# A change to a kernel

A Trainium2 kernel in raw Bass for eight cores. Each change is traced through the code before it is run; then its result is given, and at the end why.

## The inputs

From the reference program:

~~~python
kernel_name = 'mk_prb_d1_jaxref_1024_a71427'
def setup_inputs(seed: int = 0):
    np.random.seed(seed)
    _w = jnp.asarray
    def _L0_attn_setup():
        import jax, jax.numpy as jnp
        import numpy as np
        H = 1024
        NH = 16
        HD = H // NH
        key = jax.random.key(seed)
        ks = jax.random.split(key, 9)
        s = 0.02
        return {'hidden_states': jax.random.normal(ks[0], (2, 2048, H), dtype=jnp.float32), 'Wq': jax.random.normal(ks[1], (H, H), dtype=jnp.float32) * s, 'bq': jnp.zeros((H,), dtype=jnp.float32), 'Wk': jax.random.normal(ks[2], (H, H), dtype=jnp.float32) * s, 'bk': jnp.zeros((H,), dtype=jnp.float32), 'Wv': jax.random.normal(ks[3], (H, H), dtype=jnp.float32) * s, 'bv': jnp.zeros((H,), dtype=jnp.float32), 'Wo': jax.random.normal(ks[4], (H, H), dtype=jnp.float32) * s, 'bo': jnp.zeros((H,), dtype=jnp.float32)}
    _L0_attn_in = _L0_attn_setup()
    def _L0_ffn_setup():
        import jax, jax.numpy as jnp
        import numpy as np
        B, N, D = (4, 2048, 1024)
        SPARSITY = 0.01
        key = jax.random.key(seed)
        k1, k2, k3 = jax.random.split(key, 3)
        x = jax.random.normal(k1, (B, N, D), dtype=jnp.float32)
        spatial = jax.random.normal(k2, (D, D), dtype=jnp.float32) * 0.02
        freq = jnp.fft.fft(spatial, axis=-1)
        k = int(D * SPARSITY)
        mag = jnp.abs(freq)
        kth = jax.lax.top_k(mag, k)[0][:, -1:]
        w_sparse = jnp.where(mag >= kth, freq, 0.0 + 0j)
        bias = jax.random.normal(k3, (D,), dtype=jnp.float32) * 0.01
        return {'x': x, 'w_freq_real': jnp.real(w_sparse).astype(jnp.float32), 'w_freq_imag': jnp.imag(w_sparse).astype(jnp.float32), 'bias': bias}
    _L0_ffn_in = _L0_ffn_setup()
    _d = {
        "L0_attn_hidden_states": _L0_attn_in["hidden_states"],
        "L0_attn_Wq": _L0_attn_in["Wq"],
        "L0_attn_bq": _L0_attn_in["bq"],
        "L0_attn_Wk": _L0_attn_in["Wk"],
        "L0_attn_bk": _L0_attn_in["bk"],
        "L0_attn_Wv": _L0_attn_in["Wv"],
        "L0_attn_bv": _L0_attn_in["bv"],
        "L0_attn_Wo": _L0_attn_in["Wo"],
        "L0_attn_bo": _L0_attn_in["bo"],
        "L0_ffn_w_freq_real": _L0_ffn_in["w_freq_real"],
        "L0_ffn_w_freq_imag": _L0_ffn_in["w_freq_imag"],
        "L0_ffn_bias": _L0_ffn_in["bias"],
    }
    _x0 = _d["L0_attn_hidden_states"]
    _d["L0_attn_hidden_states"] = jax.random.normal(jax.random.fold_in(jax.random.key(seed), 1), (8, 4096, 1024), dtype=_x0.dtype)
    del _x0
    return _d
~~~

## The kernel

This version passes the check below. Parts that the changes do not touch are left out, as marked.

~~~python
import contextlib
import numpy as np
import concourse.bass as bass
import concourse.mybir as mybir
from concourse.bass_utils import run_bass_kernel_spmd
F32 = mybir.dt.float32
F16 = mybir.dt.float16
AF = mybir.ActivationFunctionType
ALU = mybir.AluOpType
T = 4096
D = 1024
NPAIR = 8
NG = 64
NST = 16
NSTEP = NG * NST
NTT = T // 128
NP = 5
LN64 = float(np.log(64.0))
SLOTS_A_PHASE = 6.7
SLOTS_FIRST = 7.4
FEW_ADDED = 14
NBIG = 24
BIG_FROM = 124
Z_SLOTS = 5.0
OVERDRAW = 2.7
ONE_PASS = 2
NROW = 192 - 8 * ONE_PASS
CHORE_A_PHASE = 1.2
NXH = 6
AHEAD = 4
NXT = 7
FIRST_F = 20
EARLY_Q = (56, 57, 58, 59)
def pair_of(g):
    return g // 8
def added(g):
    return FEW_ADDED if g < 16 else NST
def d1_kinds(cp):
    return [("D1", cp + 2 * c, a) for a in range(8) for c in range(2)]
def d2_kinds(r):
    return [("D2", r, b, pp) for b in range(2) for pp in range(2)]
class Plan:
    def __init__(self):
        self.jobs = []
        self.head = []
        self.slots = []
        self.done = []
        self.chores = []
        self.chore_ord = {}
        self.z_at = {}
        self.tail = []
        self.fil_ord = {}
        self.con_ord = {}
        self.key_ord = {}
        self.where = {}
        self.bank = {}
        self.before = {}
        self.holder = [None] * 7
        self._build()
    @staticmethod
    def n_slots(kind):
        return {"V": 16, "F": 9, "D1": 4, "D2": 8, "O1": 6, "O2": 2, "OF": 8}.get(kind[0], 8)
    def all_of(self, kind):
        return self.n_slots(kind) * self.cost(kind)
    @staticmethod
    def cost(kind):
        return 0.5 if kind[0] in ("V", "D2") else 1.0
    def _begin(self, kind, bank=0):
        self.jobs.append(kind)
        j = len(self.jobs) - 1
        self.where[kind] = j
        self.bank[j] = bank
        self.before[j] = self.holder[bank]
        self.holder[bank] = j
        return j
    def _end(self, j):
        if self.jobs[j][0] != "Z":
            self.fil_ord[j] = len(self.fil_ord)
        if self.jobs[j][0] == "K" and self.jobs[j][1] == 0:
            self.key_ord[j] = len(self.key_ord)
        else:
            self.con_ord[j] = len(self.con_ord)
    def _build(self):
# ... lines 84 to 95 left out
        todo = []
        dft = []
        for cp in range(2):
# ... lines 99 to 103 left out
        back = dft + [("V", 1, b) for b in range(16)]
# ... lines 105 to 108 left out
        first = []
        ended_at, chore_at = {}, {}
        now, at, credit, time = None, 0, 0.0, 0.0
        self.last_on_s2 = self.holder[1]
        def job_ready(kind, s):
            if kind[0] == "D1":
                cp = kind[1] % 2
                return chore_at.get(("U", cp, kind[2], 5 if cp else 3), s) < s - 2
            if kind[0] == "D2":
                return chore_at.get(("W", kind[1], 9), s) < s - 3
            if kind[0][0] == "O":
                need = [("Q", 56), ("Q", 57), ("V", 3, 15), ("K", 7, 1), ("F", 15)]
                return all(ended_at.get(k, s) < s - 10 for k in need)
            if kind[0] == "Q" and kind[1] in EARLY_Q:
                return ended_at.get(("V", 3, 15), s) < s
            return True
        def chore_ready(c, s):
            if c[0] == "U":
                if c[2] >= 2:
                    need = [("D1", c[1], c[2] - 2), ("D1", c[1] + 2, c[2] - 2)]
                else:
                    need = d1_kinds(0)[-4:] if c[1] else []
                n = 8 * c[1] + c[2]
                if n >= 9 and ended_at.get(("D2", 2, 1, 1), s) > s - 4:
                    return False
                if n >= 2 and chore_at.get(("U", *divmod(n - 2, 8), 1), s) > s - 4:
                    return False
            else:
                need = d1_kinds(c[1] % 2)
                if c[1] >= 2:
                    need = need + d2_kinds(c[1] - 2)
                elif c[1] == 1:
                    need = need + d2_kinds(2)
            return all(ended_at.get(k, s) < s for k in need)
        for s in range(NSTEP):
            g, d = divmod(s, NST)
            p, qs = divmod(g, 8)
            if d == 0:
                if g == 48:
                    first += [("K", 7, 0), ("K", 7, 1)] + [("Q", i) for i in EARLY_Q]
                    back += [("O1", i) for i in range(8 * ONE_PASS, 64)]
# ... lines 150 to 154 left out
                    first.append(("Q", g + 2))
                if p < 6 or (p == 6 and qs >= 2):
                    first.append(("K", p + 1, qs))
            if p == 7 and qs >= 1 and d == 4:
                back += [("OF" if qs - 1 < ONE_PASS else "O2", 8 * (qs - 1) + i) for i in range(8)]
            mine, here, ended = [], [], []
            if s >= NST and s % 2 == 0:
                a_phase = SLOTS_FIRST if s < 256 else SLOTS_A_PHASE
                credit = min(credit + a_phase, a_phase)
                time = min(time + CHORE_A_PHASE, 2.0)
            while todo and chore_ready(todo[0], s) and time > 0.0:
                c = todo.pop(0)
                time -= 0.7 if c[0] == "W" and c[2] < 6 else 0.42
                chore_at[c] = s
                self.chore_ord[c] = len(self.chore_ord)
                mine.append(c)
            if s >= NST and d == 2:
                assert now is None
                credit -= Z_SLOTS if g <= 16 else 2.5
                self.z_at[s] = self._begin(("Z", g - 1))
                self._end(self.z_at[s])
            elif s >= NST and (s % 2 == 0 or now is None and p == 7 and not first
                               and back and back[0][0] == "O2"):
                if now is None:
                    pick = next((q for q in (first, back) if q and job_ready(q[0], s)
                                 and (d or self.all_of(q[0]) <= credit + OVERDRAW)), None)
                    if pick is not None:
                        now, at = self._begin(pick.pop(0)), 0
                if now is not None:
                    kind = self.jobs[now]
                    n = self.n_slots(kind) - at
                    if d and n * self.cost(kind) > credit + OVERDRAW:
                        n = min(n, (self.n_slots(kind) + 1) // 2)
                    here = [(now, at + i) for i in range(n)]
                    credit -= n * self.cost(kind)
                    at += n
                    if at == self.n_slots(kind):
                        self._end(now)
                        ended.append(now)
                        ended_at[kind] = s
                        now = None
            self.chores.append(mine)
            self.slots.append(here)
            self.done.append(ended)
        assert not todo
        assert now is None or self.jobs[now][0][0] == "O"
        self.open_at_end = (now, at)
# ... lines 202 to 204 left out
        for kind in back:
# ... lines 206 to 215 left out
        self.ended_at = ended_at
# ... lines 217 to 221 left out
            for a, b in zip(parts, parts[1:]):
                assert self.row_of[(a, r)] + NXH <= self.row_of[(b, r)]
        for g in range(2, NG):
            assert ended_at[("Q", g)] < NST * g - 2
        for p in range(1, 8):
            assert ended_at[("K", p, 7)] < 8 * NST * p - 2
        for v in range(1, 4):
            for i in range(16):
                assert ended_at[("V", v, i)] < 16 * NST * v + i - 2
def build_nc():
    plan = Plan()
    jobs = plan.jobs
    nc = bass.Bass("TRN2", target_bir_lowering=False, dynamic_dma_scratch_size=8192)
    x_d = nc.dram_tensor("x", [T, D], F32, kind="ExternalInput").ap()
    wq_d = nc.dram_tensor("wq", [128, 8, 1024], F32, kind="ExternalInput").ap()
    wk_d = nc.dram_tensor("wk", [128, 8, 1024], F32, kind="ExternalInput").ap()
    wv_d = nc.dram_tensor("wv", [128, 4, 2048], F32, kind="ExternalInput").ap()
    wo_d = nc.dram_tensor("wo", [128, 8, 1024], F32, kind="ExternalInput").ap()
    bqk_d = nc.dram_tensor("bqkT", [128, 16], F32, kind="ExternalInput").ap()
    bo_d = nc.dram_tensor("bo_row", [1, D], F32, kind="ExternalInput").ap()
    fb_d = nc.dram_tensor("fb_row", [1, D], F32, kind="ExternalInput").ap()
    bv_d = nc.dram_tensor("bv_row", [4, 512], F32, kind="ExternalInput").ap()
    wr_d = nc.dram_tensor("wr", [128, 8, 1024], F32, kind="ExternalInput").ap()
    wi_d = nc.dram_tensor("wi", [128, 8, 1024], F32, kind="ExternalInput").ap()
    tw_d = nc.dram_tensor("twid", [128, 6144], F16, kind="ExternalInput").ap()
    ident_d = nc.dram_tensor("ident", [128, 128], F16, kind="ExternalInput").ap()
    eb_d = nc.dram_tensor("eb", [128, 128], F16, kind="ExternalInput").ap()
    one_d = nc.dram_tensor("ones", [128, 64], F16, kind="ExternalInput").ap()
    out_d = nc.dram_tensor("out", [T, D], F32, kind="ExternalOutput").ap()
    part_d = nc.dram_tensor("part_scr", [64, 128, 512], F32, kind="Internal").ap()
    def sb(name, cols, dt=F16):
        return nc.alloc_sbuf_tensor(name, [128, cols], dt).ap()
    XNT = sb("xnt", 8 * T)
    SL = sb("slots", 9 * 4096)
    KB = sb("kbuf", 2 * 4096)
    QB = sb("qbuf", 3 * 512)
    PB = sb("pbuf", NP * 2048)
    PSB = sb("psum_p", 2 * 2048)
    WKB = sb("wkb", 2 * 1024)
    WQB = sb("wqb", 2 * 1024)
    WVB = sb("wvb", 2048)
    XH = sb("xh", NXH * 512, F32)
    RT = sb("rt", 512, F32)
    POS = sb("po_copy", 512, F32)
    R16 = sb("r16", 16, F32)
    BVB = sb("bvb", 512)
    BZ = sb("bz", 1024)
    EB = sb("ebt", 128)
    ID = sb("identt", 128)
    ONE = sb("onest", 64)
    BQK = sb("bqkt", 16, F32)
    ST = sb("st", 2 * 12, F32)
    MV = sb("mv", 8 * 2, F32)
    LNV = sb("lnv", 8, F32)
    RSTD = sb("rstd", 8, F32)
    NMR = sb("nmr", 8, F32)
    EPSB = sb("epsb", 1, F32)
    def slot(i):
        return SL[:, i * 4096:(i + 1) * 4096]
    def ot(p):
        return slot(8 if p == 0 else p - 1)
    def pbuf(s):
        return PB[:, (s % NP) * 2048:(s % NP + 1) * 2048]
    def psb(g):
        return PSB[:, (g % 2) * 2048:(g % 2 + 1) * 2048]
    def qbuf(g):
        if g == 63:
            return WVB[:, 0:512]
        if g in EARLY_Q:
            return WVB[:, (g - EARLY_Q[0]) * 512:(g - EARLY_Q[0] + 1) * 512]
        return QB[:, (g % 3) * 512:(g % 3 + 1) * 512]
    def kbuf(p):
        return KB[:, (p % 2) * 4096:(p % 2 + 1) * 4096]
    def row_at(n):
        if n < BIG_FROM:
            return n % NXH, n // NXH
        return NXH + (n - BIG_FROM) % NBIG, (n - BIG_FROM) // NBIG
# ... lines 299 to 304 left out
    def xh(n):
        return XH[:, (n % NXH) * 512:(n % NXH + 1) * 512]
    MM = SL[:, 6 * 4096:8 * 4096]
    GB = SL[:, 2 * 4096:4 * 4096]
    TMP = SL[:, 4 * 4096:4 * 4096 + 2048]
    TW = SL[:, 4 * 4096 + 2048:6 * 4096]
    WB = [WVB, TMP]
    xh16 = XH.bitcast(F16)
    EO = [xh16[:, i * 512:(i + 1) * 512] for i in range(2)]
    UB = xh16[:, 1024:3072]
    x_a = SL[:, 2 * 4096:5 * 4096 + 2048].bitcast(F32)
    XT = [x_a[:, i * 1024:(i + 1) * 1024] for i in range(NXT)]
    XN = [SL[:, 5 * 4096 + 2048 + i * 1024:5 * 4096 + 3072 + i * 1024] for i in range(2)]
    def ub(c, a):
        return UB[:, ((a % 2) * 2 + c) * 512:((a % 2) * 2 + c + 1) * 512]
    def tw(r, cc):
        return TW[:, (2 * r + cc) * 768:(2 * r + cc + 1) * 768]
    def gq(c, q):
        return GB[:, c * 4096 + q * 1024:c * 4096 + (q + 1) * 1024]
    def vq(c, rho):
        return {0: gq(c, 0), 1: TMP[:, 0:1024], 2: gq(c, 1), 3: TMP[:, 1024:2048]}[rho]
    def part(ap, m):
        return ap.rearrange("p (c m k) -> p m c k", c=2, m=2)[:, m]
    ps = [nc.alloc_psum_tensor(f"pS{i}", [128, 1024], F32).ap() for i in range(3)]
    po = nc.alloc_psum_tensor("pO", [128, 512], F32).ap()
    pf = [nc.alloc_psum_tensor("pF", [128, 512], F32).ap(),
          ps[2][:, 512:1024], ps[2][:, 0:512], ps[0][:, 0:512], ps[0][:, 512:1024],
          ps[1][:, 0:512], ps[1][:, 512:1024]]
    ptr = ps[2][:, 0:512].bitcast(F16)
    def sbuf_of(u):
        return u % 2 if u < 2 * NST else (u - 2 * NST + 2) % 3
    def last_user(u):
        return next(w for w in range(u - 1, -1, -1) if sbuf_of(w) == sbuf_of(u))
    with contextlib.ExitStack() as stack:
        def sem(name):
            return stack.enter_context(nc.semaphore(name))
# ... lines 341 to 346 left out
        s_wv = sem("wv_in")
# ... lines 348 to 362 left out
        s_sc = sem("scores")
        s_ex = sem("exps")
        s_pv = sem("pv")
        s_add = sem("adds")
        s_z = sem("sums")
        s_nrm = sem("norm")
        s_poc = sem("po_copied")
        s_fil = sem("filler")
        s_con2 = sem("consumed")
        blk = stack.enter_context(nc.Block())
        def wait_normed(eng, t):
            if t % 2:
                eng.wait_ge(s_xo, t // 2 + 1)
            else:
                eng.wait_ge(s_xn, t // 2 + 1)
        def wait_consumed(eng, j):
            if j in plan.key_ord:
                eng.wait_ge(s_key, plan.key_ord[j] + 1)
            else:
                eng.wait_ge(s_con2, plan.con_ord[j] + 1)
        def adds_at(s):
            g, d = divmod(s, NST)
            return sum(added(i) - 1 for i in range(g)) + min(max(d, 1), added(g) - 1)
        @blk.tensor
        def _(te):
            def transposes(t):
                wait_normed(te, t)
                if t >= 1:
                    te.wait_ge(s_xt, t)
                for j in range(8):
                    at = 512 * (j % 2) + j // 2
                    last = te.transpose(ptr[:, j * 128:(j + 1) * 128],
                                        XN[t % 2][:, at:at + 509:4], ID)
                last.then_inc(s_tp, 1)
# ... lines 397 to 467 left out
            def scores(u):
                g, kc = divmod(u, 32)
                p = pair_of(g)
                if kc == 0:
                    te.wait_ge(s_con2, plan.con_ord[plan.where[("Q", g)]] + 1)
                    if g % 8 == 0 and g > 0:
                        te.wait_ge(s_con2, plan.con_ord[plan.where[("K", p, 7)]] + 1)
                if g == 0 and kc % 4 == 0:
                    wait_consumed(te, plan.where[("K", 0, kc // 4)])
                if u == 2 * NST:
                    te.wait_ge(s_xt, NTT)
                    wait_consumed(te, plan.last_on_s2)
                elif u >= 2:
                    te.wait_ge(s_ex, last_user(u) + 1)
                k, q, b = kbuf(p), qbuf(g), ps[sbuf_of(u)]
                te.matmul(b[:, 0:512], k[0:64, kc * 128:(kc + 1) * 128], q[0:64, :],
                          start=True, stop=True)
                te.matmul(b[:, 512:1024], k[64:128, kc * 128:(kc + 1) * 128], q[64:128, :],
                          start=True, stop=True, tile_position=(64, 0)).then_inc(s_sc, 1)
            def values(u):
                g, kc = divmod(u, 32)
                p = pair_of(g)
                te.wait_ge(s_ex, u + 1)
                if kc == 0 and g >= 1:
                    te.wait_ge(s_poc, g)
                if g % 16 == 0 and kc % 2 == 0:
                    te.wait_ge(s_con2, plan.con_ord[plan.where[("V", p // 2, kc // 2)]] + 1)
                v, b = slot(p)[:, kc * 128:(kc + 1) * 128], po
                e = pbuf(u // 2)[:, (u % 2) * 1024:(u % 2 + 1) * 1024]
                te.matmul(b[0:64, :], v[:, 0:64], e[:, 0:512], start=(kc == 0), stop=(kc == 31),
                          skip_group_check=True)
                mm = te.matmul(b[64:128, :], v[:, 64:128], e[:, 512:1024], start=(kc == 0),
                               stop=(kc == 31), tile_position=(0, 64), skip_group_check=True)
                if u % 2 == 1:
                    mm.then_inc(s_pv, 1)
            def sums(j):
                g = jobs[j][1]
                b = pf[plan.bank[j]]
                wait_consumed(te, plan.before[j])
                te.wait_ge(s_add, adds_at(NST * g + NST - 1))
                te.wait_ge(s_ex, 2 * NST * (g + 1))
                parts = [psb(g)] + [pbuf(NST * g + d) for d in range(added(g), NST)]
                last = 2 * len(parts) - 1
                for n in range(2 * len(parts)):
                    e = parts[n // 2][:, (n % 2) * 1024:(n % 2 + 1) * 1024]
                    te.matmul(b[0:64, :], ONE, e[:, 0:512], start=(n == 0), stop=(n == last),
                              skip_group_check=True)
                    mm = te.matmul(b[64:128, :], ONE, e[:, 512:1024], start=(n == 0),
                                   stop=(n == last), tile_position=(0, 64), skip_group_check=True)
                mm.then_inc(s_z, 1)
            def step(s):
                scores(2 * s)
                scores(2 * s + 1)
                if s % 2:
                    for u in range(2 * s - 6, 2 * s - 2):
                        values(u)
                elif s in plan.z_at:
                    sums(plan.z_at[s])
                for j, i in plan.slots[s]:
                    filler(j, i)
            te.wait_ge(s_id, 16)
            for t in range(NTT):
                transposes(t)
# ... lines 531 to 558 left out
            for i in range(16):
                filler(vb, i)
            scores(31)
            for s in range(NST, NSTEP):
                step(s)
            now, at = plan.open_at_end
            for j in plan.tail:
                for i in range(at if j == now else 0, plan.n_slots(jobs[j])):
                    filler(j, i)
            for u in range(2 * NSTEP - 4, 2 * NSTEP):
                values(u)
            sums(plan.z_last)
            for j in plan.last:
# ... lines 572 to 574 left out
        def _(sc):
            sc.dma_start(out=ID, in_=ident_d).then_inc(s_id, 16)
            sc.dma_start(out=EB, in_=eb_d).then_inc(s_con, 16)
            sc.dma_start(out=ONE, in_=one_d).then_inc(s_con, 16)
            sc.dma_start(out=BQK, in_=bqk_d).then_inc(s_con, 16)
            def rstd(t):
                c = t % 8
                sc.wait_ge(s_st, 3 * (t + 2))
                sc.activation(LNV[:, c:c + 2], MV[:, 2 * c + 1:2 * c + 4:2], AF.Ln,
                              bias=EPSB).then_inc(s_rs, 1)
                sc.wait_ge(s_rs, t + 1)
                if t >= 8:
                    wait_normed(sc, t - 8)
                    wait_normed(sc, t - 7)
                sc.activation(RSTD[:, c:c + 2], LNV[:, c:c + 2], AF.Exp,
                              scale=-0.5).then_inc(s_rs, 1)
            def normed(t):
                c = t % 8
                sc.wait_ge(s_nm, t // 2 + 1)
                if t >= 2:
                    sc.wait_ge(s_tp, t - 1)
                sc.activation(XN[t % 2], XT[t % NXT], AF.Identity, bias=NMR[:, c:c + 1],
                              scale=RSTD[:, c:c + 1]).then_inc(s_xo, 1)
            def first_keys(b):
                j = plan.where[("K", 0, b)]
                if b == 0:
                    sc.wait_ge(s_con, 3 * 16)
                sc.wait_ge(s_fil, plan.fil_ord[j] + 1)
                sc.activation(kbuf(0)[:, b * 512:(b + 1) * 512], pf[plan.bank[j]], AF.Identity,
                              bias=BQK[:, 8:9]).then_inc(s_key, 1)
            def exps(u):
                s = u // 2
                if u % 2 == 0 and s >= NP:
                    sc.wait_ge(s_pv, s - NP + 1)
                    if (s - NP) % NST < added((s - NP) // NST):
                        sc.wait_ge(s_add, adds_at(s - NP))
                    else:
                        sc.wait_ge(s_z, (s - NP) // NST + 1)
                sc.wait_ge(s_sc, u + 1)
                sc.activation(pbuf(s)[:, (u % 2) * 1024:(u % 2 + 1) * 1024], ps[sbuf_of(u)], AF.Exp,
                              bias=-LN64, scale=0.125).then_inc(s_ex, 1)
            sc.wait_ge(s_ms, 2)
            rstd(0)
            for t in range(NTT + 4):
                if t >= 5 and t % 4 == 1:
                    first_keys(t // 4 - 1)
                if t % 2 == 0 and t < NTT:
                    normed(t + 1)
                if t < NTT:
                    sc.wait_ge(s_tp, t + 1)
                    sc.activation(XNT.rearrange("p (j t) -> p j t", j=8)[:, :, t * 128:(t + 1) * 128],
                                  ptr.rearrange("p (j t) -> p j t", j=8),
                                  AF.Copy).then_inc(s_xt, 1)
                if t >= 6:
                    exps(t - 6)
                if t % 2 == 0 and t + 2 < NTT:
                    rstd(t + 2)
            for u in range(30, 2 * NSTEP):
                exps(u)
        @blk.vector
        def _(v):
            v.memset(BZ, 0.0).then_inc(s_ms, 1)
            v.memset(EPSB, 1e-5).then_inc(s_ms, 1)
            def stats(t):
                x, c = XT[t % NXT], t % 8
                v.wait_ge(s_x[t % NXT], (t // NXT + 1) * 16)
                o = ST[:, (t % 2) * 12:(t % 2 + 1) * 12]
                v.bn_stats(o[:, 0:6], x[:, 0:512]).then_inc(s_st, 1)
                v.bn_stats(o[:, 6:12], x[:, 512:1024]).then_inc(s_st, 1)
                v.wait_ge(s_st, 3 * t + 2)
                if t >= 8:
                    wait_normed(v, t - 8)
                v.bn_aggr(MV[:, 2 * c:2 * c + 2], o).then_inc(s_st, 1)
            def consume(j):
                kind, b = jobs[j], pf[plan.bank[j]]
                v.wait_ge(s_fil, plan.fil_ord[j] + 1)
                if kind[0] == "K":
                    p, tb = kind[1:]
                    op = v.tensor_scalar(kbuf(p)[:, tb * 512:(tb + 1) * 512], b,
                                         BQK[:, 8 + p:9 + p], None, ALU.add)
                elif kind[0] == "Q":
                    p = kind[1] // 8
                    op = v.tensor_scalar(qbuf(kind[1]), b, BQK[:, p:p + 1], None, ALU.add)
                elif kind[0] == "V":
                    g2, tt = kind[1:]
                    dst = SL[:, 2 * g2 * 4096:(2 * g2 + 2) * 4096].rearrange(
                        "p (r k c) -> p k r c", r=2, k=32)[:, 2 * tt:2 * tt + 2]
                    op = v.tensor_tensor(dst, b.rearrange("p (k r c) -> p k r c", k=2, r=2),
                                         BVB.rearrange("p (k r c) -> p k r c", k=2, r=2), ALU.add)
                elif kind[0] == "D1":
                    r, a = kind[1:]
                    q, cc = divmod(a, 2)
                    op = v.tensor_copy(gq(r // 2, q)[:, cc * 512:(cc + 1) * 512], b)
                elif kind[0] == "D2":
                    r, nb, pp = kind[1:]
                    jm = 2 * r + nb
                    dst = MM[:, jm * 1024:(jm + 1) * 1024].rearrange(
                        "p (k r) -> p r k", r=4)[:, 2 * pp:2 * pp + 2]
                    op = v.tensor_scalar_mul(dst, b.rearrange("p (r k) -> p r k", r=2), 1.0 / D)
                else:
                    n = plan.row_of[kind]
                    b_at, use = row_at(n)
                    v.wait_ge(s_hl[b_at], (use + 1) * 16)
                    op = v.tensor_tensor(row_buf(n), b, row_buf(n), ALU.add)
                op.then_inc(s_con2, 1)
            def chore(c):
                n = plan.chore_ord[c]
                if n >= 1:
                    v.wait_ge(s_dft, n)
                if c[0] == "U":
                    cp, a, i = c[1:]
                    n = 8 * cp + a
                    ws = WB[n % 2].rearrange("p (m q c) -> p m q c", m=2, q=4)
                    if i == 0:
                        v.wait_ge(s_w[n % 2], 32 * (n // 2 + 1))
                    if i < 2:
                        if i == 0 and (cp or a >= 2):
                            prev = ("D1", cp + 2, a - 2) if a >= 2 else ("D1", 2, 6 + a)
                            v.wait_ge(s_fil, plan.fil_ord[plan.where[prev]] + 1)
                        op = v.tensor_tensor(EO[i].rearrange("p (m c) -> p m c", m=2),
                                             ws[:, :, i], ws[:, :, i + 2],
                                             ALU.subtract if cp else ALU.add)
                    elif cp == 0:
                        op = v.tensor_tensor(ub(i - 2, a), EO[0], EO[1],
                                             ALU.subtract if i == 3 else ALU.add)
                    else:
                        k, m = divmod(i - 2, 2)
                        op = v.tensor_tensor(ub(k, a)[:, m * 256:(m + 1) * 256],
                                             EO[0][:, m * 256:(m + 1) * 256],
                                             EO[1][:, (1 - m) * 256:(2 - m) * 256],
                                             ALU.add if k == m else ALU.subtract)
                else:
                    r, i = c[1:]
                    k = r // 2
                    t0, t1 = TMP[:, 0:1024], TMP[:, 1024:2048]
                    if i == 0 and r:
                        prev = ("D2", {2: 0, 1: 2, 3: 1}[r], 1, 1)
                        v.wait_ge(s_fil, plan.fil_ord[plan.where[prev]] + 1)
                    if i == 0:
                        v.wait_ge(s_con2, plan.con_ord[plan.where[("D1", r % 2 + 2, 7)]] + 1)
                    if i < 4:
                        lo, hi = gq(k, i // 2), gq(k, i // 2 + 2)
                        op = v.tensor_tensor(hi if i % 2 else (t1 if i else t0), lo, hi,
                                             ALU.subtract if i % 2 else ALU.add)
                    elif i < 6:
                        op = v.tensor_tensor(gq(k, i - 4), t0, t1,
                                             ALU.subtract if i == 5 else ALU.add)
                    else:
                        w, m = divmod(i - 6, 2)
                        op = v.tensor_tensor(part((t1 if w else t0), m), part(gq(k, 2), m),
                                             part(gq(k, 3), 1 - m),
                                             ALU.add if w == m else ALU.subtract)
                op.then_inc(s_dft, 1)
            def norm(j):
                g = jobs[j][1]
                p, qs = divmod(g, 8)
                v.wait_ge(s_z, g + 1)
                v.transpose(RT, pf[plan.bank[j]]).then_inc(s_con2, 1)
                v.wait_ge(s_con2, plan.con_ord[j] + 1)
                v.reciprocal(R16, RT[:, 0:512:32]).then_inc(s_nrm, 1)
                v.wait_ge(s_nrm, 3 * g + 1)
                v.transpose(RT.rearrange("p (b c) -> p b c", c=32),
                            R16.unsqueeze(2).to_broadcast([128, 16, 32])).then_inc(s_nrm, 1)
                v.wait_ge(s_nrm, 3 * g + 2)
                if g < NG - 1:
                    v.wait_ge(s_poc, g + 1)
                else:
                    v.wait_ge(s_pv, NSTEP)
                v.tensor_tensor(ot(p)[:, qs * 512:(qs + 1) * 512], POS if g < NG - 1 else po, RT,
                                ALU.mult).then_inc(s_nrm, 1)
            def copy_po(g):
                v.wait_ge(s_pv, NST * (g + 1))
                if g >= 1:
                    v.wait_ge(s_nrm, 3 * g)
                v.tensor_copy(POS, po).then_inc(s_poc, 1)
            def add(s):
                g, d = divmod(s, NST)
                if d == 1:
                    v.wait_ge(s_ex, 2 * s + 2)
                    if g >= 2:
                        v.wait_ge(s_z, g - 1)
                    v.tensor_tensor(psb(g), pbuf(s - 1), pbuf(s), ALU.add).then_inc(s_add, 1)
                elif 1 < d < added(g):
                    v.wait_ge(s_ex, 2 * s + 2)
                    v.wait_ge(s_add, adds_at(s) - 1)
                    v.tensor_tensor(psb(g), psb(g), pbuf(s), ALU.add).then_inc(s_add, 1)
            def normed(t):
                c = t % 8
                v.wait_ge(s_rs, t + 2)
                if t >= 2:
                    v.wait_ge(s_tp, t - 1)
                v.tensor_scalar(XN[t % 2], XT[t % NXT], MV[:, 2 * c:2 * c + 1], RSTD[:, c:c + 1],
                                ALU.subtract, ALU.mult).then_inc(s_xn, 1)
# ... lines 768 to 779 left out
            for t in range(NTT + 5):
# ... lines 781 to 783 left out
                if t == 5:
                    v.wait_ge(s_con, 3 * 16)
                    v.wait_ge(s_wv, 48)
                if 5 <= t:
                    for j in plan.head[t - 5]:
# ... lines 789 to 791 left out
                    stats(t + 3)
                if t >= 8 and t % 2 == 0:
                    add((t - 8) // 2)
            for s in range(15, NSTEP):
                for j in plan.done[s]:
                    if jobs[j][0] == "V" and jobs[j][2] == 0:
                        v.wait_ge(s_wv, (jobs[j][1] + 1) * 48)
                    consume(j)
                if s % NST == 1:
                    copy_po(s // NST - 1)
                if s in plan.z_at:
                    norm(plan.z_at[s])
                add(s)
                for c in plan.chores[s]:
                    chore(c)
            for j in plan.tail:
                consume(j)
            norm(plan.z_last)
# ... lines 810 to 820 left out
            def tile(d, r):
                return d[(r // 2) * 128:(r // 2 + 1) * 128, (r % 2) * 512:(r % 2 + 1) * 512]
# ... lines 823 to 843 left out
                sp.dma_start(out=tile(out_d, r) if kind in ("O2", "OF") else part_d[r],
                             in_=row_buf(n)).then_inc(s_hs[row_at(n)[0]], 16)
# ... lines 846 to 849 left out
            def fil(kind):
                return plan.fil_ord[plan.where[kind]] + 1
# ... lines 852 to 864 left out
            def load_wk(p):
                if p >= 2:
                    gp.wait_ge(s_fil, fil(("K", p - 2, 7)))
                gp.dma_start(out=WKB[:, (p % 2) * 1024:(p % 2 + 1) * 1024],
                             in_=wk_d[:, p, :]).then_inc(s_wk[p % 2], 16)
# ... lines 870 to 929 left out
    def by_column(w, n):
        return np.ascontiguousarray(
            np.asarray(w, f).T[feature].reshape(8, 128, n, D // n).transpose(1, 2, 0, 3).reshape(128, n, 8 * D // n))
# ... lines 933 to 960 left out
~~~

## The check

Each version is built for the chip and then run in the instruction-level simulator with its race detector on. The run must end, and the outputs must be finite and agree with the reference within bounds. A version can fail by a data race, a semaphore race, a deadlock, NaN or inf, wrong values, a read of memory that it has not written, or a refusal by the build. The simulator fills memory that was never written with NaN and refuses most reads of bytes that still belong to an earlier tile.

## Change 1, to the kernel above

~~~diff
--- before.py
+++ after.py
@@ -14,20 +14,23 @@
 NST = 16
 NSTEP = NG * NST
 NTT = T // 128
-NP = 5
+NP = 6
+HEAD_TILES = 32
+NPER = (2 * NSTEP - HEAD_TILES) // 3
 LN64 = float(np.log(64.0))
-SLOTS_A_PHASE = 6.7
-SLOTS_FIRST = 7.4
+SLOTS_FIRST = 4.6
+SLOTS_A_PERIOD = 4.7
+PHASE = 8.0
 FEW_ADDED = 14
 NBIG = 24
 BIG_FROM = 124
-Z_SLOTS = 5.0
+Z_SLOTS = 2.0
 OVERDRAW = 2.7
 ONE_PASS = 2
 NROW = 192 - 8 * ONE_PASS
-CHORE_A_PHASE = 1.2
-NXH = 6
-AHEAD = 4
+CHORE_A_PERIOD = 1.0
+NXH = 4
+AHEAD = 2
 NXT = 7
 FIRST_F = 20
 EARLY_Q = (56, 57, 58, 59)
@@ -35,6 +38,15 @@
     return g // 8
 def added(g):
     return FEW_ADDED if g < 16 else NST
+def unit_of(u):
+    return (u - HEAD_TILES) // 3
+def exps_to(u):
+    if u < HEAD_TILES:
+        return u + 1
+    k, i = divmod(u - HEAD_TILES, 3)
+    return HEAD_TILES + 2 * k + (2 if i == 2 else 1)
+def issued_in(u):
+    return unit_of(u) if (u - HEAD_TILES) % 3 == 2 else unit_of(u) - 1
 def d1_kinds(cp):
     return [("D1", cp + 2 * c, a) for a in range(8) for c in range(2)]
 def d2_kinds(r):
@@ -43,9 +55,10 @@
     def __init__(self):
         self.jobs = []
         self.head = []
-        self.slots = []
-        self.done = []
-        self.chores = []
+        self.phases = {}
+        self.done = {}
+        self.chores = {}
+        self.valued = {}
         self.chore_ord = {}
         self.z_at = {}
         self.tail = []
@@ -113,12 +126,12 @@
         def job_ready(kind, s):
             if kind[0] == "D1":
                 cp = kind[1] % 2
-                return chore_at.get(("U", cp, kind[2], 5 if cp else 3), s) < s - 2
+                return chore_at.get(("U", cp, kind[2], 5 if cp else 3), s) < s - 1
             if kind[0] == "D2":
-                return chore_at.get(("W", kind[1], 9), s) < s - 3
+                return chore_at.get(("W", kind[1], 9), s) < s - 2
             if kind[0][0] == "O":
                 need = [("Q", 56), ("Q", 57), ("V", 3, 15), ("K", 7, 1), ("F", 15)]
-                return all(ended_at.get(k, s) < s - 10 for k in need)
+                return all(ended_at.get(k, s) < s - 7 for k in need)
             if kind[0] == "Q" and kind[1] in EARLY_Q:
                 return ended_at.get(("V", 3, 15), s) < s
             return True
@@ -129,9 +142,9 @@
                 else:
                     need = d1_kinds(0)[-4:] if c[1] else []
                 n = 8 * c[1] + c[2]
-                if n >= 9 and ended_at.get(("D2", 2, 1, 1), s) > s - 4:
+                if n >= 9 and ended_at.get(("D2", 2, 1, 1), s) > s - 3:
                     return False
-                if n >= 2 and chore_at.get(("U", *divmod(n - 2, 8), 1), s) > s - 4:
+                if n >= 2 and chore_at.get(("U", *divmod(n - 2, 8), 1), s) > s - 3:
                     return False
             else:
                 need = d1_kinds(c[1] % 2)
@@ -140,10 +153,18 @@
                 elif c[1] == 1:
                     need = need + d2_kinds(2)
             return all(ended_at.get(k, s) < s for k in need)
-        for s in range(NSTEP):
-            g, d = divmod(s, NST)
-            p, qs = divmod(g, 8)
-            if d == 0:
+        def pick_from(k):
+            for q in (first, back):
+                if q and job_ready(q[0], k) and self.all_of(q[0]) <= credit + OVERDRAW:
+                    return q
+            return None
+        group, zg, done_v, o2_from = -1, 0, 27, {}
+        for k in range(-1, NPER):
+            c = HEAD_TILES + 3 * k
+            while group < min(c + 3, 2 * NSTEP - 1) // 32:
+                group += 1
+                g = group
+                p, qs = divmod(g, 8)
                 if g == 48:
                     first += [("K", 7, 0), ("K", 7, 1)] + [("Q", i) for i in EARLY_Q]
                     back += [("O1", i) for i in range(8 * ONE_PASS, 64)]
@@ -155,47 +176,81 @@
                     first.append(("Q", g + 2))
                 if p < 6 or (p == 6 and qs >= 2):
                     first.append(("K", p + 1, qs))
-            if p == 7 and qs >= 1 and d == 4:
-                back += [("OF" if qs - 1 < ONE_PASS else "O2", 8 * (qs - 1) + i) for i in range(8)]
-            mine, here, ended = [], [], []
-            if s >= NST and s % 2 == 0:
-                a_phase = SLOTS_FIRST if s < 256 else SLOTS_A_PHASE
-                credit = min(credit + a_phase, a_phase)
-                time = min(time + CHORE_A_PHASE, 2.0)
-            while todo and chore_ready(todo[0], s) and time > 0.0:
-                c = todo.pop(0)
-                time -= 0.7 if c[0] == "W" and c[2] < 6 else 0.42
-                chore_at[c] = s
-                self.chore_ord[c] = len(self.chore_ord)
-                mine.append(c)
-            if s >= NST and d == 2:
-                assert now is None
-                credit -= Z_SLOTS if g <= 16 else 2.5
-                self.z_at[s] = self._begin(("Z", g - 1))
-                self._end(self.z_at[s])
-            elif s >= NST and (s % 2 == 0 or now is None and p == 7 and not first
-                               and back and back[0][0] == "O2"):
-                if now is None:
-                    pick = next((q for q in (first, back) if q and job_ready(q[0], s)
-                                 and (d or self.all_of(q[0]) <= credit + OVERDRAW)), None)
-                    if pick is not None:
-                        now, at = self._begin(pick.pop(0)), 0
-                if now is not None:
-                    kind = self.jobs[now]
-                    n = self.n_slots(kind) - at
-                    if d and n * self.cost(kind) > credit + OVERDRAW:
-                        n = min(n, (self.n_slots(kind) + 1) // 2)
-                    here = [(now, at + i) for i in range(n)]
-                    credit -= n * self.cost(kind)
-                    at += n
-                    if at == self.n_slots(kind):
-                        self._end(now)
-                        ended.append(now)
-                        ended_at[kind] = s
-                        now = None
-            self.chores.append(mine)
-            self.slots.append(here)
-            self.done.append(ended)
+            if k in o2_from:
+                q = o2_from[k] - 56
+                back += [("OF" if q < ONE_PASS else "O2", 8 * q + i) for i in range(8)]
+            rate = SLOTS_FIRST if c < 512 else SLOTS_A_PERIOD
+            credit = min(credit + rate, PHASE)
+            time = min(time + CHORE_A_PERIOD, 2.5)
+            mine, items, ended = [], [], []
+            while todo and chore_ready(todo[0], k) and time > 0.0:
+                e = todo.pop(0)
+                time -= 0.7 if e[0] == "W" and e[2] < 6 else 0.42
+                chore_at[e] = k
+                self.chore_ord[e] = len(self.chore_ord)
+                mine.append(e)
+            left = PHASE
+            need = max(0, c - 4 - done_v)
+            z_lag = 0 if added(zg) < NST else 2
+            z_due = zg < NG - 1 and 32 * zg + 31 <= c + 1 - z_lag
+            in_use = False
+            if now is None and not z_due:
+                q = pick_from(k)
+                if q is not None and (self.all_of(q[0]) <= left - need or need == 0):
+                    now, at = self._begin(q.pop(0)), 0
+            if now is not None:
+                kind = self.jobs[now]
+                n = self.n_slots(kind) - at
+                items += [("f", now, at + i) for i in range(n)]
+                credit -= n * self.cost(kind)
+                left -= n * self.cost(kind)
+                self._end(now)
+                ended.append(now)
+                ended_at[kind] = k
+                now, in_use = None, True
+            n = c + 2 - done_v
+            if n < 4 and not in_use:
+                n = c + 1 - done_v
+            n = min(n, max(need, int(left)), 31 - done_v % 32 if done_v % 32 < 31 else 32)
+            if n >= 2 or need:
+                for u in range(done_v + 1, done_v + 1 + n):
+                    items.append(("v", u))
+                    self.valued[u] = k
+                done_v += n
+                left -= n
+            if z_due and not in_use:
+                j = self._begin(("Z", zg))
+                self._end(j)
+                self.z_at[k] = j
+                items.append(("z", j))
+                credit -= Z_SLOTS
+                left -= 2 + 2 * (NST - added(zg))
+                if zg >= 56:
+                    o2_from[k + 2] = zg
+                zg += 1
+            elif not in_use and left >= 2:
+                q = pick_from(k)
+                if q is not None:
+                    kind = q[0]
+                    cost = self.all_of(kind)
+                    if cost <= left + 0.01 or left >= 3.9:
+                        q.pop(0)
+                        j = self._begin(kind)
+                        n = self.n_slots(kind)
+                        if cost > left + 0.01:
+                            n = (n + 1) // 2
+                        items += [("f", j, i) for i in range(n)]
+                        credit -= n * self.cost(kind)
+                        if n == self.n_slots(kind):
+                            self._end(j)
+                            ended.append(j)
+                            ended_at[kind] = k
+                        else:
+                            now, at = j, n
+            self.chores[k] = mine
+            self.phases[k] = items
+            self.done[k] = ended
+        self.first_left = done_v + 1
         assert not todo
         assert now is None or self.jobs[now][0][0] == "O"
         self.open_at_end = (now, at)
@@ -222,12 +277,12 @@
             for a, b in zip(parts, parts[1:]):
                 assert self.row_of[(a, r)] + NXH <= self.row_of[(b, r)]
         for g in range(2, NG):
-            assert ended_at[("Q", g)] < NST * g - 2
+            assert ended_at[("Q", g)] < issued_in(32 * g) - 1
         for p in range(1, 8):
-            assert ended_at[("K", p, 7)] < 8 * NST * p - 2
+            assert ended_at[("K", p, 7)] < issued_in(256 * p) - 1
         for v in range(1, 4):
             for i in range(16):
-                assert ended_at[("V", v, i)] < 16 * NST * v + i - 2
+                assert ended_at[("V", v, i)] < self.valued[512 * v + 2 * i]
 def build_nc():
     plan = Plan()
     jobs = plan.jobs
@@ -281,7 +336,10 @@
     def ot(p):
         return slot(8 if p == 0 else p - 1)
     def pbuf(s):
-        return PB[:, (s % NP) * 2048:(s % NP + 1) * 2048]
+        return weights(2 * s, 2)
+    def weights(u, n):
+        at = (u + 4) % (2 * NP) * 1024
+        return PB[:, at:at + n * 1024]
     def psb(g):
         return PSB[:, (g % 2) * 2048:(g % 2 + 1) * 2048]
     def qbuf(g):
@@ -325,16 +383,16 @@
         return {0: gq(c, 0), 1: TMP[:, 0:1024], 2: gq(c, 1), 3: TMP[:, 1024:2048]}[rho]
     def part(ap, m):
         return ap.rearrange("p (c m k) -> p m c k", c=2, m=2)[:, m]
-    ps = [nc.alloc_psum_tensor(f"pS{i}", [128, 1024], F32).ap() for i in range(3)]
+    ps_two = nc.alloc_psum_tensor("pS01", [128, 2048], F32).ap()
+    ps_one = nc.alloc_psum_tensor("pS2", [128, 1024], F32).ap()
+    ps = [ps_two[:, 0:1024], ps_two[:, 1024:2048], ps_one]
     po = nc.alloc_psum_tensor("pO", [128, 512], F32).ap()
     pf = [nc.alloc_psum_tensor("pF", [128, 512], F32).ap(),
           ps[2][:, 512:1024], ps[2][:, 0:512], ps[0][:, 0:512], ps[0][:, 512:1024],
           ps[1][:, 0:512], ps[1][:, 512:1024]]
     ptr = ps[2][:, 0:512].bitcast(F16)
     def sbuf_of(u):
-        return u % 2 if u < 2 * NST else (u - 2 * NST + 2) % 3
-    def last_user(u):
-        return next(w for w in range(u - 1, -1, -1) if sbuf_of(w) == sbuf_of(u))
+        return u % 2 if u < HEAD_TILES else (u - HEAD_TILES) % 3
     with contextlib.ExitStack() as stack:
         def sem(name):
             return stack.enter_context(nc.semaphore(name))
@@ -474,11 +532,13 @@
                         te.wait_ge(s_con2, plan.con_ord[plan.where[("K", p, 7)]] + 1)
                 if g == 0 and kc % 4 == 0:
                     wait_consumed(te, plan.where[("K", 0, kc // 4)])
-                if u == 2 * NST:
+                if u == HEAD_TILES + 2:
                     te.wait_ge(s_xt, NTT)
                     wait_consumed(te, plan.last_on_s2)
+                elif u > HEAD_TILES + 1:
+                    te.wait_ge(s_ex, exps_to(u - 3))
                 elif u >= 2:
-                    te.wait_ge(s_ex, last_user(u) + 1)
+                    te.wait_ge(s_ex, exps_to(u - 2))
                 k, q, b = kbuf(p), qbuf(g), ps[sbuf_of(u)]
                 te.matmul(b[:, 0:512], k[0:64, kc * 128:(kc + 1) * 128], q[0:64, :],
                           start=True, stop=True)
@@ -487,7 +547,7 @@
             def values(u):
                 g, kc = divmod(u, 32)
                 p = pair_of(g)
-                te.wait_ge(s_ex, u + 1)
+                te.wait_ge(s_ex, exps_to(u))
                 if kc == 0 and g >= 1:
                     te.wait_ge(s_poc, g)
                 if g % 16 == 0 and kc % 2 == 0:
@@ -505,7 +565,7 @@
                 b = pf[plan.bank[j]]
                 wait_consumed(te, plan.before[j])
                 te.wait_ge(s_add, adds_at(NST * g + NST - 1))
-                te.wait_ge(s_ex, 2 * NST * (g + 1))
+                te.wait_ge(s_ex, exps_to(32 * g + 31))
                 parts = [psb(g)] + [pbuf(NST * g + d) for d in range(added(g), NST)]
                 last = 2 * len(parts) - 1
                 for n in range(2 * len(parts)):
@@ -515,16 +575,14 @@
                     mm = te.matmul(b[64:128, :], ONE, e[:, 512:1024], start=(n == 0),
                                    stop=(n == last), tile_position=(0, 64), skip_group_check=True)
                 mm.then_inc(s_z, 1)
-            def step(s):
-                scores(2 * s)
-                scores(2 * s + 1)
-                if s % 2:
-                    for u in range(2 * s - 6, 2 * s - 2):
-                        values(u)
-                elif s in plan.z_at:
-                    sums(plan.z_at[s])
-                for j, i in plan.slots[s]:
-                    filler(j, i)
+            def phase(k):
+                for item in plan.phases[k]:
+                    if item[0] == "v":
+                        values(item[1])
+                    elif item[0] == "z":
+                        sums(item[1])
+                    else:
+                        filler(item[1], item[2])
             te.wait_ge(s_id, 16)
             for t in range(NTT):
                 transposes(t)
@@ -559,13 +617,19 @@
             for i in range(16):
                 filler(vb, i)
             scores(31)
-            for s in range(NST, NSTEP):
-                step(s)
+            for k in range(-1, NPER):
+                c = HEAD_TILES + 3 * k
+                if k >= 0:
+                    scores(c + 2)
+                if k + 1 < NPER:
+                    scores(c + 3)
+                    scores(c + 4)
+                phase(k)
             now, at = plan.open_at_end
             for j in plan.tail:
                 for i in range(at if j == now else 0, plan.n_slots(jobs[j])):
                     filler(j, i)
-            for u in range(2 * NSTEP - 4, 2 * NSTEP):
+            for u in range(plan.first_left, 2 * NSTEP):
                 values(u)
             sums(plan.z_last)
             for j in plan.last:
@@ -602,16 +666,25 @@
                 sc.wait_ge(s_fil, plan.fil_ord[j] + 1)
                 sc.activation(kbuf(0)[:, b * 512:(b + 1) * 512], pf[plan.bank[j]], AF.Identity,
                               bias=BQK[:, 8:9]).then_inc(s_key, 1)
-            def exps(u):
-                s = u // 2
-                if u % 2 == 0 and s >= NP:
+            def wait_weights_free(s):
+                if s >= NP:
                     sc.wait_ge(s_pv, s - NP + 1)
                     if (s - NP) % NST < added((s - NP) // NST):
                         sc.wait_ge(s_add, adds_at(s - NP))
                     else:
                         sc.wait_ge(s_z, (s - NP) // NST + 1)
+            def exps(u):
+                if u % 2 == 0:
+                    wait_weights_free(u // 2)
                 sc.wait_ge(s_sc, u + 1)
-                sc.activation(pbuf(s)[:, (u % 2) * 1024:(u % 2 + 1) * 1024], ps[sbuf_of(u)], AF.Exp,
+                sc.activation(weights(u, 1), ps[sbuf_of(u)], AF.Exp,
+                              bias=-LN64, scale=0.125).then_inc(s_ex, 1)
+            def exps_two(u):
+                wait_weights_free(u // 2)
+                if u % 2:
+                    wait_weights_free(u // 2 + 1)
+                sc.wait_ge(s_sc, u + 2)
+                sc.activation(weights(u, 2), ps_two, AF.Exp,
                               bias=-LN64, scale=0.125).then_inc(s_ex, 1)
             sc.wait_ge(s_ms, 2)
             rstd(0)
@@ -629,8 +702,11 @@
                     exps(t - 6)
                 if t % 2 == 0 and t + 2 < NTT:
                     rstd(t + 2)
-            for u in range(30, 2 * NSTEP):
+            for u in range(30, HEAD_TILES):
                 exps(u)
+            for k in range(NPER):
+                exps_two(HEAD_TILES + 3 * k)
+                exps(HEAD_TILES + 3 * k + 2)
         @blk.vector
         def _(v):
             v.memset(BZ, 0.0).then_inc(s_ms, 1)
@@ -750,12 +826,12 @@
             def add(s):
                 g, d = divmod(s, NST)
                 if d == 1:
-                    v.wait_ge(s_ex, 2 * s + 2)
+                    v.wait_ge(s_ex, exps_to(2 * s + 1))
                     if g >= 2:
                         v.wait_ge(s_z, g - 1)
                     v.tensor_tensor(psb(g), pbuf(s - 1), pbuf(s), ALU.add).then_inc(s_add, 1)
                 elif 1 < d < added(g):
-                    v.wait_ge(s_ex, 2 * s + 2)
+                    v.wait_ge(s_ex, exps_to(2 * s + 1))
                     v.wait_ge(s_add, adds_at(s) - 1)
                     v.tensor_tensor(psb(g), psb(g), pbuf(s), ALU.add).then_inc(s_add, 1)
             def normed(t):
@@ -792,18 +868,23 @@
                     stats(t + 3)
                 if t >= 8 and t % 2 == 0:
                     add((t - 8) // 2)
-            for s in range(15, NSTEP):
-                for j in plan.done[s]:
-                    if jobs[j][0] == "V" and jobs[j][2] == 0:
-                        v.wait_ge(s_wv, (jobs[j][1] + 1) * 48)
-                    consume(j)
-                if s % NST == 1:
-                    copy_po(s // NST - 1)
-                if s in plan.z_at:
-                    norm(plan.z_at[s])
-                add(s)
-                for c in plan.chores[s]:
-                    chore(c)
+            for k in range(-1, NPER):
+                c = HEAD_TILES + 3 * k
+                for u in range(c, c + 3):
+                    if u % 2 and u > 29:
+                        add(u // 2)
+                for e in plan.chores[k]:
+                    chore(e)
+                for item in plan.phases[k]:
+                    if item[0] == "v" and item[1] % 32 == 31 and item[1] < 2 * NSTEP - 1:
+                        copy_po(item[1] // 32)
+                    elif item[0] == "z":
+                        norm(item[1])
+                    elif item[0] == "f" and item[2] == plan.n_slots(jobs[item[1]]) - 1:
+                        j = item[1]
+                        if jobs[j][0] == "V" and jobs[j][2] == 0:
+                            v.wait_ge(s_wv, (jobs[j][1] + 1) * 48)
+                        consume(j)
             for j in plan.tail:
                 consume(j)
             norm(plan.z_last)
~~~

### Trace

1. The diff in order.
   - Constants: `NP` 5 to 6, `NXH` 6 to 4, `AHEAD` 4 to 2, new rates, `HEAD_TILES`, `NPER`.
   - Helpers: `exps_to`, `unit_of` and `issued_in` count ScalarE instructions per score tile.
   - `Plan`: periods of three tiles replace steps. Each period has an item list of fillers, values and sums. The closing asserts are restated.
   - Buffers: `pbuf` goes through `weights`. PSUM `pS0` and `pS1` become one `pS01` of 2048 columns.
   - TensorE: the waits on `s_ex` are restated; `phase(k)` replaces `step(s)`.
   - ScalarE: `exps_two` covers two tiles and raises `s_ex` once.
   - VectorE: the main loop follows the item list for `copy_po`, `norm` and `consume`.
   - Left out in part: `_build` (job order, tail), `filler`, `load`, `row_buf`. They are not guessed at.

2. Does the space hold? `PB` grows by 2048 fp16, 4096 bytes. `XH` shrinks by 2*512 fp32, 4096 bytes. The sum is unchanged. `UB = xh16[:, 1024:3072]` fits in the 4096 fp16 elements of the smaller `XH`. PSUM is 4+2+1+1 = 8 banks. Closed.

3. Is a 2048-column PSUM read legal on ScalarE? The Trainium skill on ScalarE gives a free dimension of up to 4K in PSUM, and its advanced details allow several banks in one read. Output: `at=(u+4)%12*1024`. For u=32, 35, 38, 41 this gives blocks 0, 3, 6, 9, so two blocks never cross 12. For `pbuf`, block (2s+4)%12 is even and at most 10. Legal.

4. Does `s_ex` count right? The head gives 32 increments, and period k gives 33+2k after the pair and 34+2k after the single. `exps_to(32)=33`, `exps_to(33)=33`, `exps_to(34)=34`, `exps_to(2047)=1376`. 2016/3 = 672 periods, exact. `s_sc` rises in tile order 31, 32, 33, 34, and `exps_two` waits for u+2.

5. Are score buffers released before rewriting? Tile 32 (buffer 0) waits `exps_to(30)`, tile 33 waits `exps_to(31)`, tile 34 waits `s_xt` and `last_on_s2`, and tile 35 waits `exps_to(32)`, the last reader of buffer 0. Every later tile waits on u-3 in the same buffer. No bank is shared by a write and a read.

6. Can `exps_two` overwrite a weight tile still in use? For odd u=35 it writes the halves of s=17 and s=18. `wait_weights_free` is called for both, each waiting on `s_pv`, then `s_add` or `s_z`, for s-6. An odd single tile has no wait of its own, but its pair, with odd u-2, waited for slot u//2. The lines close it.

7. Is a group's sum issued before the weights it guards are needed? For the first groups, tile 32g+40 needs `s_z` of g. `z_due` becomes true at c from 32g+30 to 32g+32, and one open job can put it off one period. The latest is c=32g+35, before the period whose scores need that exponential. No hang there.

8. VectorE order of `copy_po` and `norm`. `norm(g)` waits `v.wait_ge(s_poc, g + 1)`. Only `copy_po(g)` raises `s_poc` to g+1, and VectorE issues it at the item `("v", 32g+31)`. So that item must stand before `("z", g)` in the item lists. The old loop had this fixed: `copy_po` at `s % NST == 1`, `norm` at d == 2.

9. Does the planner guarantee it? `z_due` tests only `32 * zg + 31 <= c + 1 - z_lag`; `done_v` is not tested. The values in that period number `min(n, max(need, int(left)), 31 - done_v % 32 ...)` and are placed only `if n >= 2 or need`.
   - Enter with `done_v` = 32g+29: the cap is 2, two values go in, fine.
   - Enter with `done_v` = 32g+31: fine already.
   - Enter with `done_v` = 32g+30: the cap is 1. `need = max(0, c - 4 - done_v)` is 0 for every c up to 32g+34. n is 1, so no value is placed, yet z is.

   In that case `norm(g)` waits for a copy that VectorE would issue only later.

10. First trips. At k=-1, c=29, `done_v`=27: if no filler is taken, n=31-27=4 and the cap is 4, so `done_v`=31. At k=0, c=32, z(0) comes after `copy_po(0)`. Group 0 closes, provided the first back job is not ready that early. Group 1: if the period at c=59 takes a four-slot D1 and starts at 57, it ends at 61. At c=62 the cap is 2, the values reach 63, and z(1) is safe.

11. Can `done_v` be 32g+30 on entry? For g>=16, `z_lag`=2 and the sum falls at c = 32g+32, +33 or +34. The period before has c = 32g+29, +30 or +31.
    - With no filler and a start of c-1, n=3 is under 4, so n=2 and the period ends at c+1. For c=32g+29 that is 32g+30.
    - With an O1 filler of cost 6, `left`=2, so at most two values go in. After a period ending at c+2 the next starts at c-1 and ends at c+1; another O1 starts at c-2 and ends at c; another ends at c-1. For c = 32g+29, 32g+30, 32g+31 these are all 32g+30.

12. How often? With jobs of cost 8 (K, Q, V), a filler period places no values and the next places six. `done_v` then ends at c-1 or c+2, giving 28 or 31 at c≡29 modulo 32. The middle of the run may therefore be clean. The DFT stretch (cost 4) and the output stretch from group 48 (O1 cost 6, O2 cost 2) drift through the other residues over many groups. The exact job order is partly left out, so the hit is likely rather than shown for a named group.

13. Does anything rescue such a case? If a job is still open, `in_use` delays z. By c=32g+35 `need` is 1 and the value is placed, so only the delayed case is rescued. The printed asserts test Q, K and V endings, not z against `valued`. TensorE finishes `sums`, VectorE stands on `s_poc`, `values(32g+32)` waits for `s_poc` as well, `s_pv` stops, the exponentials stop, and nothing moves again.

14. Remaining places. `psb(g)` reuse waits `s_z` at g-1. `Q(g+2)` enters once the scores of g-1 have been issued, and its consumer waits `s_fil`. At k=-1 the VectorE loop takes only u=31, where the head adds left off at step 14. These close.

15. Weighing. Weights, score buffers and counts hold. The one open place is the item order of step 9: z may be placed while the group's last value is skipped as a lone item. Groups 0 and 1 appear to escape, but the cost-6 and cost-2 stretches make the bad residue probable in at least one later group. The forecast is a hang on VectorE at `s_poc`; a pass would need every group to miss that residue.

Verdict before the run: it deadlocks (chance of passing: 36 in 100).

### Result

The version deadlocked.

~~~text
DeadlockException: Deadlock detected!
simulate(): machine quiescent with 5 timeline(s) still parked — deadlock:
  Core 0: DVE waits for an instruction of its own.
  Core 0: DVE is stuck at I-24416 (EventSemaphore, just before kernel.py:819): po_copied (Sem191) is 8 and must be >= 9. DVE I-24437 (TensorCopy, kernel.py:825) would add 1, but comes 21 instructions after this wait, on the same engine; 54 more instructions would add to it.
  Core 0: PE is stuck at I-3202 (EventSemaphore, just before kernel.py:557): po_copied (Sem191) is 8 and must be >= 9. DVE I-24437 (TensorCopy, kernel.py:825) would add 1, but comes 21 instructions after I-24416, where DVE is stuck; 54 more instructions would add to it.
  Core 0: PL is stuck at I-29192 (EventSemaphore, just before kernel.py:962): filler (Sem192) is 89 and must be >= 120. PE I-3243 (Matmult, kernel.py:466) would add 1, but comes 41 instructions after I-3202, where PE is stuck; 326 more instructions would add to it.
  Core 0: SP is stuck at I-28417 (EventSemaphore, just before kernel.py:925): consumed (Sem193) is 89 and must be >= 130. DVE I-24428 (TensorScalarPtr, kernel.py:733) would add 1, but comes 12 instructions after I-24416, where DVE is stuck; 382 more instructions would add to it.
  Core 0: ACT is stuck at I-18592 (EventSemaphore, just before kernel.py:687): pv (Sem187) is 144 and must be >= 145. PE I-3207 (Matmult, kernel.py:559) would add 1, but comes 5 instructions after I-3202, where PE is stuck; 879 more instructions would add to it.
~~~

## Trying a fix

Step 9 found it. DVE's `po_copied` 8 against 9 is `norm(8)` ahead of `copy_po(8)`, 21 instructions later; PE's same wait is `values(288)`. ACT's `pv` 144 shows value 287 issued. The lone value must be listed before its group's sum.

~~~diff
--- before.py
+++ after.py
@@ -213,5 +213,6 @@
                 n = c + 1 - done_v
             n = min(n, max(need, int(left)), 31 - done_v % 32 if done_v % 32 < 31 else 32)
-            if n >= 2 or need:
+            closes = z_due and not in_use and done_v % 32 == 30 and n == 1
+            if n >= 2 or need or closes:
                 for u in range(done_v + 1, done_v + 1 + n):
                     items.append(("v", u))
~~~

When z is due and no filler is in use, `c + 1` reaches the group's last tile and `left` is 8, so an entry at 30 modulo 32 gives n of 1, now placed before z. The sum moves no later within its period, so the weight waits keep their distance. Later items shift, which may trip the V, Q or K asserts or show a fault in the output stretch; the left-out parts keep that risk real. Chance of passing: 69 in 100.

The patched version passed the check.

The pass confirms that value 287 belongs before `("z", 8)`, and with it the order at every later group. It does not show which entry period skipped the value, and the patched version was not run on a chip. The patch cures the fault: where a sum would find one value left, that value is placed first. It gives up only the skipping of a lone value there. One sentence of the try is inexact: within its period the sum does come later, behind the one value now placed first; it is the period that stays the same. No printed assert tests a sum against `valued`; one could.

## Why change 1 failed

The rule is from the code: VectorE issues in item order, and `norm` waits for a count that only `copy_po` on the same engine raises. So the group's last value must precede its z. The fixed places in the old step loop ensured it. A chip would hang as well: the Trainium skill gives VectorE a strict FIFO queue and names unsatisfiable waits as a hang cause.

The trace in hindsight. The forecast was right. Step 9 decided it, with the true cause. Step 1 is loose on the helpers: only `exps_to` counts ScalarE instructions, while `unit_of` and `issued_in` give periods. Step 13, "only the delayed case is rescued", is false for the early groups whose sum first falls due at c=32g+30 or 32g+31. For group 8 a delay goes from c=287 to 290, where `need` is max(0, 286-286)=0, so the value would still be skipped. Step 15 put the danger in "the cost-6 and cost-2 stretches"; O1 jobs join only at `g == 48`, and the hang came at group 8. Step 11 worked only g>=16; for g<16 with z at 32g+31, an end of c+2 at c=32g+28 gives 32g+30. Step 12 inferred a clean middle from c≡29 alone; where the sum falls at 32g+34, the same pattern's end of c-1 at c=32g+31 is also 32g+30, so that inference does not hold. The doubt of step 12, whether a group meets the residue, is settled by the message. The job order rested on lines partly left out.

To carry over. When a planner emits one item list that fixes the order on an in-order engine, check that the condition placing a waiting item tests the placement of the item that raises its semaphore, or that this item is always placed first, including the case where a cap leaves one unit that is skipped.
